# A change to a kernel

A Trainium2 kernel in raw Bass. Each change is traced through the code before it is run; then its result is given, and at the end why.

## The inputs

From the reference program:

~~~python
kernel_name = 'mk_macaron_d1_jaxref_r8_ea4a94'
~~~

The reference program's inputs, by name, type and shape:

~~~text
L0_attn_x: float32 [4, 1024, 128]
L0_attn_w_down_q: float32 [64, 128]
L0_attn_w_down_kv: float32 [64, 128]
L0_attn_w_up_q: float32 [1024, 64]
L0_attn_w_up_k: float32 [1024, 64]
L0_attn_w_up_v: float32 [1024, 64]
L0_attn_w_out: float32 [128, 1024]
L0_attn_ln_scale: float32 [128]
L0_attn_ln_bias: float32 [128]
L0_ffn_Wg: float32 [8, 128, 128]
L0_ffn_Wu: float32 [8, 128, 128]
L0_ffn_Wd: float32 [8, 128, 128]
L0_ffn_Wr: float32 [128, 8]
L0_ffn_temperature: float32 [1]
~~~

## The kernel

This version passes the check below. Parts that the changes do not touch are left out, as marked.

~~~python
from contextlib import ExitStack
import numpy as np
import concourse.bass as bass
from concourse import mybir
F32 = mybir.dt.float32
F16 = mybir.dt.float16
ALU = mybir.AluOpType
ACT = mybir.ActivationFunctionType
AX = mybir.AxisListType
B, S, D = 4, 1024, 128
H, DH = 16, 64
E, I = 8, 128
P = 128
T = B * S
NT = T // P
NQ = T // 512
TB = S // P
PAIRS = H // 2
UNITS = B * PAIRS
# ... lines 20 to 35 left out
def build(nc, x, wg, wu, wd, wr, temp, wdq, wdkv, wup_in, wuv, wo, lns, lnb, rope, out):
    with ExitStack() as ctx:
        def sb(name, shape, dt=F32):
            return ctx.enter_context(nc.sbuf_tensor(name, shape, dt))
        def sem(name):
            return ctx.enter_context(nc.semaphore(name))
        ps = ctx.enter_context(nc.psum_tensor("ps", [P, 8, 512], F32))
        xg = sb("xg", [P, B + 2, TB, D])
        xs = xg[:, 1:B + 1].rearrange("p b t d -> p (b t) d")
        ident = sb("ident", [P, P])
# ... lines 46 to 53 left out
        GT = (B + 2) * TB
# ... lines 55 to 57 left out
        rstd, nmr, rstd2, rr, nmrr, rstd_1 = (
            sb(n, [P, GT]) for n in ("rstd", "minus_mean_rstd", "rstd2", "rstd_both", "minus_mean_both", "rstd_plus_1"))
        in_sbuf = sb("chain_temporaries", [P, 8, GT])
        in_psum = ps[:, 4, 0:8 * GT].rearrange("p (c n) -> p c n", c=8)
        cq_t, ckv_t = xt_hi, xt_lo
        CV = 2 * DH + 1
        cv_all = sb("cv_all", [P, NT, CV], F16)
# ... lines 65 to 67 left out
        wdn = sb("w_down_twice", [P, 2, 2, DH])
        lnsb = sb("lnsb", [P, 2])
# ... lines 70 to 72 left out
        area_at = [0]
        def carve(n, dt=F32):
            words = n if dt is F32 else n // 2
            a = area[:, area_at[0]:area_at[0] + words]
            area_at[0] += words
            assert area_at[0] <= big, area_at
            return a if dt is F32 else a.bitcast(dt)
        FFN_WORDS, RING = 9 * 1024, 4
        area_at[0] = FFN_WORDS
# ... lines 82 to 96 left out
        split = [(st_r, wr_hi[:], wr_lo[:])] + [(st[n], *(t[:].rearrange("p e i -> p (e i)") for t in w_ffn[n]))
# ... lines 98 to 179 left out
        def chain(v, s, base):
            at = [0]
            def link(make, back=1):
                done = base + (at[0] + 1 - back)
# ... lines 184 to 188 left out
        def norm(v, g, groups, s_chain, base, s_done, home, twice=False):
            link, at = chain(v, s_chain, base)
            at_g = slice(g * TB, (g + groups) * TB)
            rt, nm, rt2, both, nmb, plus1, md = (t[:, at_g] for t in (rstd, nmr, rstd2, rr, nmrr, rstd_1, m_dif))
# ... lines 193 to 225 left out
        area_at[0] = 0
        qk = {n: carve(4 * S, F16).rearrange("p (u h n) -> p u h n", u=2, h=2) for n in ("Q1", "K1")}
        here, area_at[0] = area_at[0], big - (2 * 2 * S + TB * P)
# ... lines 229 to 242 left out
        area_at[0] = here
        p32_even = carve(2 * 1024).rearrange("p (s n) -> p s n", s=2)
# ... lines 245 to 249 left out
        rc = carve(4 * 512).rearrange("p (s c n) -> p s c n", s=2, c=2)
        r_hi = carve(12 * 512, F16).rearrange("p (b c n) -> p b c n", b=3, c=2)
        r_lo = carve(12 * 512, F16).rearrange("p (b c n) -> p b c n", b=3, c=2)
        cxt_hi = carve(S, F16).rearrange("p (t n) -> p t n", t=TB)
        cxt_lo = carve(S, F16).rearrange("p (t n) -> p t n", t=TB)
# ... lines 255 to 258 left out
        s_mf, s_mr = sem("misc_filled"), sem("misc_read")
        s_rc, s_rh, s_rl = sem("rotated_sum"), sem("rotated_hi"), sem("rotated_lo")
        s_sq, s_sk = ([[sem(f"{n}_stacked_{k}_{hd}") for hd in range(2)] for k in range(2)] for n in "qk")
        s_mm, s_mmz, s_mrow = sem("max_columns_done"), sem("max_columns_zeroed"), sem("max_row_stored")
        s_s, s_e32, s_e16, s_ea = sem("scores"), sem("exp_f32"), sem("exp_hi"), sem("exp_f32_in_place")
        s_pd, s_pp = sem("p_lo_dve"), sem("p_lo_pool")
        s_pv, s_rs, s_cx = sem("pv"), sem("row_sums_inverted"), sem("context")
        s_oh = sem("context_T_hi")
        def ffn(name):
# ... lines 268 to 283 left out
            first = name == "f1"
# ... lines 285 to 297 left out
            ROUTE_LINKS = 25
# ... lines 299 to 301 left out
            with nc.Block() as block:
                @block.sync
                def _(sp):
                    o_v = out.rearrange("(n p) d -> p n d", p=P)
                    def weights_to_all(i, t, k):
                        if k % E == 0:
                            sp.wait_ge(s_wo[k // E], 16 * (t + 1))
                        if i >= RING:
                            sp.wait_ge(s_gw, i - (RING - 1))
                        row = w_out[t, k // E, k % E, :].unsqueeze(0)
                        sp.dma_start(w_all[:, i % RING, :], row.broadcast_to([P, 512])).then_inc(s_wa[i % RING], 16)
                    def rows_out(t, a):
                        sp.wait_ge(s_wt, 2 * t + (a + 1))
                        sp.dma_start(w_out[t, a], w_rows[0:E, t % 2, a, :]).then_inc(s_wo[a], 16)
                    def write_out(n0, n1, added):
                        sp.wait_ge(s_y, added)
                        sp.dma_start(o_v[:, n0:n1, :], xs[:, n0:n1, :]).then_inc(s_out, 16)
                    def turn(t, last):
                        for k in range(16):
                            weights_to_all(t * 16 + k, t, k)
                            if not last and k >= 14:
                                rows_out(t + 1, k - 14)
                            if not first and t > 0 and k == 8:
                                write_out(TB * (t - 1), TB * t, 2 * t + 1)
                    if first:
                        load_sync(sp)
                    rows_out(0, 0)
                    rows_out(0, 1)
                    turns(turn)
                    if first:
                        sp.wait_ge(s_rope, 16)
                    else:
                        write_out(TB * (B - 1), TB * (B - 1) + 4, 2 * B)
                        write_out(TB * (B - 1) + 4, TB * B, 2 * B + 1)
                        sp.wait_ge(s_out, (B + 1) * 16)
                @block.tensor
                def _(pe):
                    def transpose(p, a):
                        pe.wait_ge(s_xn, 2 * p + (a + 1))
                        if a == 1:
                            pe.wait_ge(s_xlo, 2 * p + 1)
                        elif p > 0:
                            pe.wait_ge(s_y, 2 * p - 1)
                        for j in range(4):
                            last = nc.tensor.transpose(ps[:, 7, P * j:P * j + P], xn[:, a, j, :], ident[:])
                        last.then_inc(s_xT, 1)
                    def router(p):
                        pe.wait_ge(s_xlo, 2 * p + 2)
                        for j in range(TB):
                            cols = bass.ds(p * S + P * j, P)
# ... lines 352 to 365 left out
                    def gate_up(i, t, k):
                        e, b = k % E, k % 2
                        cols = bass.ds(t * S + 512 * (k // E), 512)
# ... lines 369 to 422 left out
                def _(act):
                    def normed(p, a):
                        act.wait_ge(s_rstd, min(p + 1, 3))
                        if p > 0:
                            act.wait_ge(s_xT, 2 * p + (a - 1))
                        for j in range(4):
                            n = 4 * a + j
                            xj = xg[:, bass.ds(p + 1, 1), n, :].rearrange("p b d -> p (b d)")
                            at_n = bass.ds((p + 1) * TB + n, 1)
                            last = nc.scalar.activation(xn[:, a, j, :], xj, ACT.Identity, scale=rstd[:, at_n], bias=nmr[:, at_n])
                        last.then_inc(s_xn, 1)
# ... lines 434 to 436 left out
                    def tanh_z(p):
                        act.wait_ge(s_zr, p + 1)
                        nc.scalar.activation(th, z, ACT.Tanh, scale=0.5).then_inc(s_th, 1)
                    def tanh_dist(p):
                        act.wait_ge(s_th, p + 1)
                        th_ = th.rearrange("p t e -> p (t e)")
                        for m, width in enumerate((0.1, 0.3)):
                            nc.scalar.activation(t01[:, m], th_, ACT.Tanh, scale=0.5 * 0.5 / width,
                                                 bias=tanh_bias[:, m:m + 1]).then_inc(s_tt, 1)
                        act.wait_ge(s_tt, 2 * p + 2)
                        nc.scalar.activation(abs01, t01, ACT.Abs, scale=0.5).then_inc(s_ex, 1)
                    def rows(p, a):
                        act.wait_ge(s_wr, 2 * p + (a + 1))
                        nc.scalar.copy(w_rows[0:E, p % 2, a, :], ps[0:E, 6, :]).then_inc(s_wt, 1)
                    def silu(i, t, k):
# ... lines 452 to 454 left out
                        nc.scalar.activation(gate[:, k % 2, :], ps[:, k % 2, :], ACT.Silu).then_inc(s_si, 1)
# ... lines 456 to 490 left out
                def _(pool):
                    def turn(t, last):
                        for k in range(16):
                            i = t * 16 + k
                            pool.wait_ge(s_si, i + 1)
                            pool.wait_ge(s_wa[i % RING], 16 * (i // RING + 1))
                            if i >= 2:
                                pool.wait_ge(s_hw, i - 1)
                            nc.gpsimd.tensor_tensor(gw[:, k % 2, :], gate[:, k % 2, :], w_all[:, i % RING, :],
                                                    ALU.mult).then_inc(s_gw, 1)
                            if first and k == 11:
                                up_low(pool, t)
                    if first:
                        identities(pool)
                    if first:
                        low_halves(pool)
                    turns(turn)
                @block.vector
                def _(v):
                    def lo(p, a):
                        v.wait_ge(s_xhi, 2 * p + (a + 1))
                        cols = bass.ds(p * S + 512 * a, 512)
                        nc.vector.tensor_tensor(xt_lo[:, cols], ps[:, 7, :], xt_hi[:, cols], ALU.subtract).then_inc(s_xlo, 1)
                    def logits(p):
                        v.wait_ge(s_z, p + 1)
                        nc.vector.tensor_scalar(z, ps[:, 7, 0:TB * E].rearrange("p (t e) -> p t e", e=E), rtemp[:, 0:1],
                                                None, ALU.mult).then_inc(s_zr, 1)
# ... lines 518 to 521 left out
                    def route(p):
                        link, at = chain(v, s_rc, p * ROUTE_LINKS)
# ... lines 524 to 527 left out
                        parts = []
                        def do(make, back=1):
                            parts.append(lambda: link(make, back))
                        parts.append(lambda: v.wait_ge(s_ex, p + 1))
# ... lines 532 to 534 left out
                        parts.append(lambda: v.wait_ge(s_zr, p + 1))
# ... lines 536 to 557 left out
                        def normalized():
                            assert at[0] == ROUTE_LINKS, at
                            v.wait_ge(s_rc, p * ROUTE_LINKS + ROUTE_LINKS)
                            tt(w, w, wide(r7), ALU.mult).then_inc(s_routed, 1)
                        return parts + [normalized]
                    def add_y(t, a):
# ... lines 564 to 566 left out
                        nc.vector.scalar_tensor_tensor(xq, y_, 0.5, xq, ALU.mult, ALU.add).then_inc(s_y, 1)
                    def turn(t, last):
# ... lines 569 to 572 left out
                        if not last:
                            between[3].append(lambda: lo(t + 1, 0))
                            between[5].append(lambda: lo(t + 1, 1))
                            after_[6].append(lambda: logits(t + 1))
                            jobs = [(route(t + 1), {k: 8 for k in range(7, 11)})]
                            if t == 0:
                                jobs.append((norm(v, 3, 2, s_ch, norm_at[0], s_rstd, in_psum)[0],
                                             {0: 4, 2: 4, 3: 4, 4: 4, 5: 4, 11: 5, 12: 5, 13: 5, 14: 5}))
                            for parts, n_after in jobs:
                                for k in range(16):
                                    for _ in range(n_after.get(k, 0)):
# ... lines 584 to 591 stand in the diff
                                after_[k] = []
                                if k == 1:
                                    after_[k].append(others.pop(0))
                                while mine or others:
                                    for some in (others, mine):
                                        if some:
                                            after_[k].append(some.pop(0))
                            assert not parts
                        if first and last:
                            for k in range(13):
                                after_[2 + k].append(lambda k=k: clear(v, k))
                        for k in range(16):
# ... lines 604 to 609 left out
                            nc.vector.tensor_tensor(hw[:, b, :], gw[:, b, :], ps[:, 2 + b, :], ALU.mult).then_inc(s_hw, 1)
# ... lines 611 to 615 left out
                    parts, at_ = norm(v, 1, 1, s_ch, 0, s_rstd, in_psum)
# ... lines 617 to 626 left out
                    nc.vector.memset(ps[:, 7, :], 0.0).then_inc(s_y0, 1)
# ... lines 628 to 630 left out
                    norm_parts, at_ = norm(v, 2, 1, s_ch, at_, s_rstd, in_psum)
# ... lines 632 to 635 left out
                    norm_parts = norm_parts[TB:]
                    while norm_parts or route_parts:
                        for parts in (route_parts, norm_parts):
                            if parts:
                                parts.pop(0)()
                    if first:
                        latent_out_low(v)
                        for c in (2, 3):
                            v.wait_ge(s_x[c], 16)
                    v.wait_ge(s_y0, 1)
                    turns(turn)
# ... lines 647 to 743 stand in the diff
        def tiles(kind, off, hd, *span):
            return [(kind, off, hd, i) for i in range(*span)]
# ... lines 746 to 757 stand in the diff
        def items(s, left):
            u = UNITS - 1 - left
            return [i for i in plan[s] if (2 * u + i[1] < CHUNKS if i[0] == "R" else i[1] <= left)]
        def read_by(item, left):
            return [i for s in range(STEPS) for i in items(s, left)].index(item) + 1
        def buffer_of(c):
            return ((c // 4) % 2, 2)[(c // 2) % 2], slice(512 * (c % 2), 512 * (c % 2) + 512)
        def rotation_read(c):
            if c < 7:
# ... lines 767 to 778 left out
        with nc.Block() as block:
            @block.tensor
            def _(pe):
                def misc(item, u, k, n, par, ot_read=None):
                    kind, off, hd, i = item
                    w, slot = u + off, (k + off) % 2
                    bank = ps[:, 6 + par, :]
                    if n >= 2:
                        pe.wait_ge(s_mr, n - 1)
# ... lines 788 to 793 stand in the diff
                        nc.tensor.matmul(bank, wup[:, which, 0, j0:j0 + P], src, start=True, stop=False)
                        last = nc.tensor.matmul(bank, wup[:, which, 1, j0:j0 + P], src, start=False, stop=True)
                    elif kind == "A":
                        if i == 0:
                            pe.wait_ge(s_sq[slot][hd], (w // 2 + 1) * 48)
                            pe.wait_ge(s_sk[slot][hd], (w // 2 + 1) * 48)
                        qt, kh = i // 2, i % 2
                        last = nc.tensor.matmul(bank, qk["Q1"][:, slot, hd, P * qt:P * qt + P],
                                                qk["K1"][:, slot, hd, 512 * kh:512 * kh + 512], start=True, stop=True)
                    elif kind == "M":
                        pe.wait_ge(s_mm, w * 2 + (hd + 1))
# ... lines 805 to 809 left out
                    else:
                        pe.wait_ge(s_oh, u * 2 + (i + 1))
                        pe.wait_ge(s_mr, ot_read[i])
# ... lines 813 to 818 left out
                def scores(u, k, s, kk):
                    hd, qh, kt = s // 8, (s // 4) % 2, 2 * (s % 4) + kk
                    if s % 8 == 0 and kk == 0:
                        pe.wait_ge(s_mrow, (u * 2 + (hd + 2)) * 16)
                    o = ps[:, 2 * (s % 2) + kk, :]
                    keys, qs = slice(P * kt, P * kt + P), slice(512 * qh, 512 * qh + 512)
                    nc.tensor.matmul(o, qk["K1"][:, k, hd, keys], qk["Q1"][:, k, hd, qs], start=True, stop=False)
                    return nc.tensor.matmul(o, qk["K2"][:, k, hd, keys], qk["Q2"][:, k, hd, qs], start=False, stop=True)
                def pv(u, k, s, kk):
                    kt = 2 * (s % 4) + kk
                    g = u * STEPS + s
                    latents = cv_all[:, (u // PAIRS) * TB + kt, :]
                    if kk == 0:
                        if s % 4 == 0:
                            pe.wait_ge(s_cx, u * 4 + (s // 4 + 1))
                        if g % 2 == 1:
                            pe.wait_ge(s_pd, (g + 1) // 2)
                        pe.wait_ge(s_pp, g + 1)
                    for j in range(4):
                        c = 512 * kk + P * j
                        o = ps[:, 4 + (s // 4) % 2, (DH + 1) * j:(DH + 1) * (j + 1)]
                        first = kt == 0 and j == 0
                        nc.tensor.matmul(o, p_hi[:, s % 4, c:c + P], latents[:, 0:DH + 1], start=first, stop=False,
                                         skip_group_check=True)
                        nc.tensor.matmul(o[:, 0:DH], p_hi[:, s % 4, c:c + P], latents[:, DH + 1:CV], start=False,
                                         stop=False, skip_group_check=True)
# ... lines 845 to 891 stand in the diff
                for m, item in enumerate(after):
                    misc(item, UNITS, 0, n + m, (n + m) % 2, [n + 1, n + 2])
            @block.vector
            def _(v):
                def misc(item, u, k, n, par):
                    kind, off, hd, i = item
                    w = u + off
                    bank = ps[:, 6 + par, :]
                    v.wait_ge(s_mf, n + 1)
                    if kind == "R":
# ... lines 902 to 906 left out
                        nc.vector.tensor_tensor(rb[:, c % 2, 1 - i, :], bank, sin, ALU.mult).then_inc(s_mr, 1)
                    elif kind == "A":
                        qt, kh = i // 2, i % 2
                        nc.vector.tensor_reduce(mx[:, hd, kh, qt:qt + 1], bank, AX.X, ALU.max).then_inc(s_mr, 1)
                        if i == 15:
                            v.wait_ge(s_mr, n + 1)
                            nc.vector.tensor_reduce(mm[:, hd, 0:8], mx[:, hd].rearrange("p k q -> p q k"), AX.X,
                                                    ALU.max).then_inc(s_mm, 1)
                    elif kind == "M":
                        if w > 0:
                            v.wait_ge(s_mrow, (w * 2 + hd) * 16)
# ... lines 918 to 970 stand in the diff
                    act.wait_ge(s_s, g + 1)
                    if g > 3:
                        act.wait_ge(s_pv, g - 3)
                    sc = ps[:, 2 * (s % 2):2 * (s % 2) + 2, :].rearrange("p b n -> p (b n)")
                    nc.scalar.activation(p_hi[:, s % 4, :], sc, ACT.Exp, scale=0.125).then_inc(s_e16, 1)
                    if s % 2 == 0:
                        nc.scalar.activation(p32_even[:, (s // 2) % 2, :], sc, ACT.Exp, scale=0.125).then_inc(s_e32, 1)
                    else:
                        nc.scalar.activation(p32_odd[:, (s // 2) % 2, :], ps[:, 3, :], ACT.Exp, scale=0.125).then_inc(s_e32, 1)
                        act.wait_ge(s_e16, g + 1)
                        nc.scalar.activation(ps[:, 2, :], ps[:, 2, :], ACT.Exp, scale=0.125).then_inc(s_ea, 1)
                def rot_hi(c):
                    act.wait_ge(s_rc, 2 * (c + 1))
                    group, kind = c // 4, (c // 2) % 2
                    if kind == 0 and group >= 2:
                        for done in s_sq[0] + s_sq[1]:
                            act.wait_ge(done, (group - 1) * 48)
                    if kind == 1 and group >= 1:
                        for done in s_sk[0] + s_sk[1]:
# ... lines 990 to 998 stand in the diff
                        if s + 1 < STEPS or left >= 1:
                            exps(u * STEPS + (s + 1), (s + 1) % STEPS)
                        if s in CASTS and 2 * u + CASTS[s] < CHUNKS:
                            rot_hi(2 * u + CASTS[s])
                run_units(prologue, unit)
            @block.gpsimd
            def _(pool):
                def low(g, s):
                    pool.wait_ge(s_e32, g + 1)
                    pool.wait_ge(s_e16, g + 1)
                    c0, src = (512, p32_odd) if s % 2 else (0, p32_even)
                    nc.gpsimd.tensor_tensor(p_lo[:, s % 4, c0:], src[:, (s // 2) % 2, :], p_hi[:, s % 4, c0:],
                                            ALU.subtract).then_inc(s_pp, 1)
                def rot_sum(c, i):
                    pool.wait_ge(s_mr, rotation_read(c))
                    if c >= 2:
                        pool.wait_ge(s_rl, 2 * (c - 1))
                    nc.gpsimd.tensor_tensor(rc[:, c % 2, i, :], ra[:, c % 2, i, :], rb[:, c % 2, i, :],
# ... lines 1017 to 1035 stand in the diff
                        for table, work in ((SUMS, rot_sum), (LOWS, rot_lo)):
                            if s in table and 2 * u + table[s][0] < CHUNKS:
                                work(2 * u + table[s][0], table[s][1])
                run_units(prologue, unit)
            @block.sync
            def _(sp):
                def stack(w, slot, hd, kind):
                    group, head = w // 2, 2 * (w % 2) + hd
                    sp.wait_ge(s_rh, 4 * group + 2 * kind + 2)
                    sp.wait_ge(s_rl, 2 * (4 * group + 2 * kind + 2))
                    b_ = buffer_of(4 * group + 2 * kind)[0]
# ... lines 1047 to 1051 left out
                    for name_, row, src in moves:
                        sp.dma_start(qk[name_][row:row + 64, slot, hd, :], src).then_inc((s_sq, s_sk)[kind][slot][hd], 16)
                def max_row(slot, hd, read):
                    sp.wait_ge(s_mr, read)
                    sp.dma_start(qk["Q2"][64:65, slot, hd, :], mt[0:8, hd, :]).then_inc(s_mrow, 16)
# ... lines 1057 to 1063 left out
                def unit(u, k, left, n, par):
                    max_row(k, 1, n + read_by(("M", 0, 1, 0), left))
                    if left >= 2:
                        sp.wait_ge(s_s, u * STEPS + 8)
# ... lines 1068 to 1072 left out
                    if left >= 2:
                        if u % 2 == 0:
                            stack(u + 2, k, 0, 1)
                        sp.wait_ge(s_s, (u + 1) * STEPS)
# ... lines 1077 to 1101 left out
~~~

## The check

Each version is built for the chip and then run in the instruction-level simulator with its race detector on. The run must end, and the outputs must be finite and agree with the reference within bounds. A version can fail by a data race, a semaphore race, a deadlock, NaN or inf, wrong values, a read of memory that it has not written, or a refusal by the build. The simulator fills memory that was never written with NaN and refuses most reads of bytes that still belong to an earlier tile. The race detector takes semaphore waits and drains, with what follows from them, as order. Queue order serves between TensorE's matmuls and transposes, except in the row-tile case below; on another engine it does not order a compute instruction's write after an earlier compute instruction's read, whatever the distance. It also counts as data races, when nothing orders them, two engines on one PSUM bank and 32-partition quadrant, reads included; two matmuls from different row tiles of one tiling mode into one bank and quadrant; and two Pool instructions in which different Q7 cores both read or both write the same 16 partitions, the cores being counted from each operand's start partition. A wait on an engine's compute instruction covers its earlier compute instructions. Most reads of SBUF or PSUM bytes last written under another tensor's name are refused, padding included.

## Change 1, to the kernel above

~~~diff
--- before.py
+++ after.py
@@ -584,8 +584,8 @@
                                         if parts:
                                             after_[k].append(parts.pop(0))
                                 assert not parts, len(parts)
-                        if first and t == 2:
-                            parts = norm(v, 1, 2, s_an, 0, s_ann, in_psum, True)[0]
+                        if first and t >= 2:
+                            parts, an_at[0] = norm(v, *((1, 2) if t == 2 else (3, 1)), s_an, an_at[0], s_ann, in_psum, True)
                             parts[0] = lambda stats=parts[0]: (v.wait_ge(s_y, 2 * t + 1), stats())
                             for k in range(1, 16):
                                 mine, others = [parts.pop(0) for _ in range(min(4, len(parts)))], after_[k]
@@ -647,97 +647,13 @@
                     add_y(B, 1)
         s_out = sem("out_written")
         s_an, s_ann = sem("attention_norm_chain"), sem("attention_norms")
-        NORM2_LINKS = 35
+        an_at = [0]
         ffn("f1")
-        area_at[0] = 0
-        yn = carve(2 * 512).rearrange("p (s j d) -> p s j d", s=2, j=4)
-        h32 = carve(2 * 512).rearrange("p (s n) -> p s n", s=2)
-        assert area_at[0] <= 2 * 2 * S
         s_yr, s_yn, s_yT = sem("y_residual"), sem("yn_done"), sem("yT_done")
         s_h32 = sem("h32_done")
         s_lat, s_lhi, s_llo = sem("latents_product"), sem("latents_hi"), sem("latents_lo")
-        with nc.Block() as block:
-            @block.vector
-            def _(v):
-                norm_parts = norm(v, B - 1, 2, s_an, 2 * TB + NORM2_LINKS, s_ann, in_sbuf, True)[0]
-                def some_norm(n):
-                    for f in norm_parts[:n]:
-                        f()
-                    del norm_parts[:n]
-                for q in range(NQ + 1):
-                    some_norm(12)
-                    if q < NQ:
-                        v.wait_ge(s_yn, q + 1)
-                        for n in range(4 * q, 4 * q + 4):
-                            nc.vector.tensor_scalar(xs[:, n, :], xs[:, n, :], rstd_1[:, TB + n:TB + n + 1], nmr[:, TB + n:TB + n + 1],
-                                                    ALU.mult, ALU.add).then_inc(s_yr, 1)
-                            some_norm(1)
-                    if q >= 1:
-                        p, cols, bank = q - 1, slice(512 * q - 512, 512 * q), 2 + 3 * ((q - 1) % 2)
-                        for k, dst in enumerate((cq_t, ckv_t)):
-                            v.wait_ge(s_lhi, 3 * p + k + 1)
-                            nc.vector.tensor_tensor(dst[64:128, cols], ps[64:128, bank + k, :], dst[64:128, cols],
-                                                    ALU.subtract).then_inc(s_llo, 1)
-                        v.wait_ge(s_lhi, 3 * p + 3)
-                        cvt = cv_all[:, 4 * p:4 * p + 4, :]
-                        nc.vector.tensor_tensor(cvt[:, :, DH + 1:CV], ps[:, bank + 2, 0:256].rearrange("p (t r) -> p t r", r=DH),
-                                                cvt[:, :, 0:DH], ALU.subtract).then_inc(s_llo, 1)
-            @block.scalar
-            def _(act):
-                def normed(q):
-                    if q >= 2:
-                        act.wait_ge(s_yT, q - 1)
-                    if q == NQ // 2:
-                        act.wait_ge(s_ann, 2)
-                    for j in range(4):
-                        n = 4 * q + j
-                        last = nc.scalar.activation(yn[:, q % 2, j, :], xs[:, n, :], ACT.Identity,
-                                                    scale=rr[:, TB + n:TB + n + 1], bias=nmrr[:, TB + n:TB + n + 1])
-                    last.then_inc(s_yn, 1)
-                def latents(q):
-                    cols, bank = slice(512 * q, 512 * q + 512), 2 + 3 * (q % 2)
-                    for k, dst in enumerate((cq_t, ckv_t)):
-                        act.wait_ge(s_lat, 3 * q + k + 1)
-                        nc.scalar.copy(dst[:, cols], ps[:, bank + k, :]).then_inc(s_lhi, 1)
-                    act.wait_ge(s_lat, 3 * q + 3)
-                    nc.scalar.copy(cv_all[:, 4 * q:4 * q + 4, 0:DH],
-                                   ps[:, bank + 2, 0:256].rearrange("p (t r) -> p t r", r=DH)).then_inc(s_lhi, 1)
-                normed(0)
-                for q in range(NQ):
-                    if q + 1 < NQ:
-                        normed(q + 1)
-                    act.wait_ge(s_yT, q + 1)
-                    if q >= 2:
-                        act.wait_ge(s_lat, 3 * (q - 1))
-                    nc.scalar.activation(h32[:, q % 2, :], ps[:, q % 2, :], ACT.Identity, scale=lnsb[:, 0:1],
-                                         bias=lnsb[:, 1:2]).then_inc(s_h32, 1)
-                    if q >= 1:
-                        latents(q - 1)
-                latents(NQ - 1)
-            @block.tensor
-            def _(pe):
-                def transposes(q):
-                    pe.wait_ge(s_yn, q + 1)
-                    if q >= 2:
-                        pe.wait_ge(s_h32, q - 1)
-                    for j in range(4):
-                        last = nc.tensor.transpose(ps[:, q % 2, P * j:P * j + P], yn[:, q % 2, j, :], ident[:])
-                    last.then_inc(s_yT, 1)
-                transposes(0)
-                for q in range(NQ):
-                    if q + 1 < NQ:
-                        transposes(q + 1)
-                    bank = 2 + 3 * (q % 2)
-                    pe.wait_ge(s_h32, q + 1)
-                    if q >= 2:
-                        pe.wait_ge(s_llo, 3 * (q - 1))
-                    for k in range(2):
-                        nc.tensor.matmul(ps[:, bank + k, :], wdn[:, k].rearrange("p r n -> p (r n)"), h32[:, q % 2, :],
-                                         start=True, stop=True).then_inc(s_lat, 1)
-                    for j in range(4):
-                        last = nc.tensor.matmul(ps[:, bank + 2, DH * j:DH * j + DH], h32[:, q % 2, P * j:P * j + P], wdn[:, 1, 0, :],
-                                                start=(j == 0), stop=True, skip_group_check=True)
-                    last.then_inc(s_lat, 1)
+        yn = p32_even[:, 0, :].rearrange("p (s j d) -> p s j d", s=2, j=4)
+        h32 = p32_even[:, 1, :].rearrange("p (s n) -> p s n", s=2)
         SUMS, CASTS, LOWS = {1: (6, 1), 7: (7, 0), 9: (7, 1), 15: (8, 0)}, {2: 6, 10: 7}, {3: (6, 0), 5: (6, 1), 11: (7, 0), 13: (7, 1)}
         CHUNKS = 4 * GROUPS
         STEPS = 16
@@ -746,12 +662,18 @@
         letters = {"a": tiles("A", 0, 1, 10, 16), "b": tiles("A", 1, 0, 16), "c": tiles("A", 1, 1, 10),
                    "r": [("R", n, 0, i) for n in (7, 8) for i in range(2)],
                    "T": tiles("OT", -1, 0, 2), "P": tiles("OP", -1, 0, 2), "m": tiles("M", 0, 1, 1), "n": tiles("M", 1, 0, 1)}
-        plan = {s: [letters[c].pop(0) for c in step] for s, step in enumerate(
-            "aa aaaa Tm Tbb r rPb Pbb bbbb bb bbbb bcn cccc r rcc cc c".split())}
+        of_letter = {c: list(tiles_) for c, tiles_ in letters.items()}
+        pe_order = ("axapayq apxaqay xTpqym pTxqryb xybpq rpbxqy bxPbpyqbP xpbybq bxbybpq bxbypbq bxcybpq pxncqcy rxcypq pcrxyq cxcpqy xcpcqcy").split()
+        dve_order = ("aaaL aSCaa TtLm Ttrb bL rbS bPbLbPC bb bbb LbbSb bCcbL ncc rc LcrS cc LCccc").split()
+        plan = {s: [letters[c].pop(0) for c in step if c not in "xypq"] for s, step in enumerate(pe_order)}
         assert not any(letters.values())
         letters = {"r": [("R", n, 0, i) for n in range(7) for i in range(2)], "a": tiles("A", 0, 0, 16), "m": tiles("M", 0, 0, 1),
                    "b": tiles("A", 0, 1, 10)}
-        before = [letters[c].pop(0) for c in "rrrrrrrrrraaaaaarraaaaaarraaaambbbbbbbbbb"]
+        pe_start = "ttltlrrrrtlrrrrtlaaaarrtlaaaarrtlaaaarrtaaaalmbbbbblSbbbbb"
+        dve_start = "NllrrrrNlrrrrNlaaaarrNlaaaarrlaaaarraaaalmbbbbblbbbbb"
+        act_start = "nnffnnhhxxccfnhccxfnhccxfnhxfnhxfhfhxx"
+        pool_start = "ssssoossoossoossoossoooos"
+        before = [letters[c].pop(0) for c in pe_start if c in letters]
         assert not any(letters.values())
         read_before = {item: n + 1 for n, item in enumerate(before)}
         after = [("OT", -1, 0, 0), ("OT", -1, 0, 1), ("OP", -1, 0, 0), ("OP", -1, 0, 1)]
@@ -788,6 +710,8 @@
                     if kind == "R":
                         c = 2 * u + off
                         kind_, half_ = (c // 2) % 2, c % 2
+                        if c < 7:
+                            pe.wait_ge(s_llo, 3 * half_ + kind_ + 1)
                         which = 2 * kind_ + i
                         j0, t0 = P * ((c // 4) % 4), S * (c // 16) + 512 * half_
                         src = (cq_t, ckv_t)[kind_][:, t0:t0 + 512]
@@ -845,47 +769,71 @@
                         last = nc.tensor.matmul(o, p_lo[:, s % 4, c:c + P], latents[:, 0:DH + 1], start=False,
                                                 stop=(kt == 7), skip_group_check=True)
                     return last
+                def transposes(q):
+                    pe.wait_ge(s_yn, q + 1)
+                    if q >= 1:
+                        pe.wait_ge(s_h32, q)
+                    for j in range(4):
+                        last = nc.tensor.transpose(ps[:, 0, P * j:P * j + P], yn[:, q % 2, j, :], ident[:])
+                    last.then_inc(s_yT, 1)
+                def latents(q):
+                    pe.wait_ge(s_h32, q + 1)
+                    if q >= 2:
+                        pe.wait_ge(s_llo, 3 * (q - 1))
+                    for k in range(2):
+                        nc.tensor.matmul(ps[:, 2 + 2 * k + q % 2, :], wdn[:, k].rearrange("p r n -> p (r n)"), h32[:, q % 2, :],
+                                         start=True, stop=True).then_inc(s_lat, 1)
+                    for j in range(4):
+                        at = 256 * (q % 2) + DH * j
+                        last = nc.tensor.matmul(ps[:, 1, at:at + DH], h32[:, q % 2, P * j:P * j + P], wdn[:, 1, 0, :],
+                                                start=(j == 0), stop=True, skip_group_check=True)
+                    last.then_inc(s_lat, 1)
                 def prologue():
-                    for n, item in enumerate(before):
-                        misc(item, 0, 0, n, n % 2)
-                        if n == len(before) - 6:
+                    todo, qt, ql = list(before), 0, 0
+                    for c in pe_start:
+                        if c == "t":
+                            transposes(qt)
+                            qt += 1
+                        elif c == "l":
+                            latents(ql)
+                            ql += 1
+                        elif c == "S":
+                            pe.wait_ge(s_llo, 3 * NQ)
                             for s in range(2):
                                 scores(0, 0, s, 0)
                                 scores(0, 0, s, 1).then_inc(s_s, 1)
+                        else:
+                            n = len(before) - len(todo)
+                            misc(todo.pop(0), 0, 0, n, n % 2)
+                    assert not todo and qt == NQ and ql == NQ
                 def unit(u, k, left, n, par):
                     ot_read = [n + read_by(("OT", -1, 0, i), left) for i in range(2)]
                     for s in range(STEPS):
                         g = u * STEPS + s
-                        work = []
+                        work = {}
                         if s + 2 < STEPS or left >= 1:
                             t, v_, k_ = ((s + 2), u, k) if s + 2 < STEPS else (s + 2 - STEPS, u + 1, 1 - k)
-                            def both_read(g=g):
+                            def first_half(t=t, v_=v_, k_=k_, g=g):
                                 pe.wait_ge(s_e16, g + 1)
                                 pe.wait_ge(s_e32, g + 1)
-                            def even_half0(t=t, v_=v_, k_=k_):
-                                both_read()
-                                scores(v_, k_, t, 0)
-                            def even_half1(t=t, v_=v_, k_=k_):
-                                scores(v_, k_, t, 1).then_inc(s_s, 1)
-                            def odd_half1(t=t, v_=v_, k_=k_):
-                                both_read()
-                                scores(v_, k_, t, 1)
-                            def odd_half0(t=t, v_=v_, k_=k_, g=g):
-                                pe.wait_ge(s_pd, (g + 1) // 2)
-                                scores(v_, k_, t, 0).then_inc(s_s, 1)
-                            work += [odd_half1, odd_half0] if s % 2 else [even_half0, even_half1]
+                                scores(v_, k_, t, t % 2)
+                            def second_half(t=t, v_=v_, k_=k_, g=g):
+                                if t % 2:
+                                    pe.wait_ge(s_pd, (g + 1) // 2)
+                                scores(v_, k_, t, 1 - t % 2).then_inc(s_s, 1)
+                            work["x"], work["y"] = first_half, second_half
                         if g > 0:
                             u_, k_, s_ = (u, k, s - 1) if s > 0 else (u - 1, 1 - k, STEPS - 1)
-                            work += [lambda u_=u_, k_=k_, s_=s_: pv(u_, k_, s_, 0),
-                                     lambda u_=u_, k_=k_, s_=s_: pv(u_, k_, s_, 1).then_inc(s_pv, 1)]
+                            work["p"] = lambda u_=u_, k_=k_, s_=s_: pv(u_, k_, s_, 0)
+                            work["q"] = lambda u_=u_, k_=k_, s_=s_: pv(u_, k_, s_, 1).then_inc(s_pv, 1)
                         todo = items(s, left)
-                        todo = list(todo)
-                        for c in "wiwiwiwiii":
-                            if c == "i" and todo:
+                        for c in pe_order[s]:
+                            if c in work:
+                                work[c]()
+                            elif todo and todo[0] in of_letter.get(c, ()):
                                 misc(todo.pop(0), u, k, n, par, ot_read)
                                 n, par = n + 1, 1 - par
-                            if c == "w" and work:
-                                work.pop(0)()
+                        assert not todo
                 n = run_units(prologue, unit)
                 pv(UNITS - 1, (UNITS - 1) % 2, STEPS - 1, 0)
                 pv(UNITS - 1, (UNITS - 1) % 2, STEPS - 1, 1).then_inc(s_pv, 1)
@@ -918,53 +866,86 @@
                         nc.vector.tensor_scalar(mt[0:8, hd, :], bank[0:8, 0:P], 1.0 / MAX_SCALE, None, ALU.mult).then_inc(s_mr, 1)
                     elif kind == "OT":
                         c_ = slice(4 * i, 4 * i + 4)
-                        both = bank.rearrange("p (t n) -> p t n", t=4)
-                        nc.vector.tensor_copy(cxt_hi[:, c_, :], both).then_inc(s_oh, 1)
-                        v.wait_ge(s_oh, u * 2 + (i + 1))
-                        nc.vector.tensor_tensor(cxt_lo[:, c_, :], both, cxt_hi[:, c_, :], ALU.subtract).then_inc(s_mr, 1)
+                        nc.vector.tensor_copy(cxt_hi[:, c_, :], bank.rearrange("p (t n) -> p t n", t=4)).then_inc(s_oh, 1)
                     else:
                         grp = (u + (off + PAIRS)) // PAIRS
                         xo = xg[:, bass.ds(grp, 1), 4 * i:4 * i + 4, :].rearrange("p b t d -> p (b t) d")
                         nc.vector.tensor_tensor(xo, xo, bank.rearrange("p (t d) -> p t d", d=D), ALU.add).then_inc(s_mr, 1)
+                def context_low(item, u, par):
+                    i = item[3]
+                    c_ = slice(4 * i, 4 * i + 4)
+                    v.wait_ge(s_oh, u * 2 + (i + 1))
+                    nc.vector.tensor_tensor(cxt_lo[:, c_, :], ps[:, 6 + par, :].rearrange("p (t n) -> p t n", t=4), cxt_hi[:, c_, :],
+                                            ALU.subtract).then_inc(s_mr, 1)
                 def low(g, s):
                     v.wait_ge(s_ea, (g + 1) // 2)
                     v.wait_ge(s_e16, g + 1)
                     nc.vector.tensor_tensor(p_lo[:, s % 4, 0:512], ps[:, 2, :], p_hi[:, s % 4, 0:512],
                                             ALU.subtract).then_inc(s_pd, 1)
+                def latents_low(q):
+                    cols = slice(512 * q, 512 * q + 512)
+                    for k, dst in enumerate((cq_t, ckv_t)):
+                        v.wait_ge(s_lhi, 3 * q + k + 1)
+                        nc.vector.tensor_tensor(dst[64:128, cols], ps[64:128, 2 + 2 * k + q % 2, :], dst[64:128, cols],
+                                                ALU.subtract).then_inc(s_llo, 1)
+                    v.wait_ge(s_lhi, 3 * q + 3)
+                    cvt = cv_all[:, 4 * q:4 * q + 4, :]
+                    both = ps[:, 1, 256 * (q % 2):256 * (q % 2) + 256].rearrange("p (t r) -> p t r", r=DH)
+                    nc.vector.tensor_tensor(cvt[:, :, DH + 1:CV], both, cvt[:, :, 0:DH], ALU.subtract).then_inc(s_llo, 1)
                 def prologue():
                     v.sem_inc(s_cx, 2)
-                    for n, item in enumerate(before):
-                        misc(item, 0, 0, n, n % 2)
-                        if n % 2 == 1 and 3 <= n < 11:
-                            c = (n - 3) // 2
-                            v.wait_ge(s_rh, c + 1)
-                            b_, h_ = buffer_of(c)
-                            nc.vector.tensor_tensor(r_lo[:, b_, :, h_], rc[:, c % 2], r_hi[:, b_, :, h_], ALU.subtract).then_inc(s_rl, 2)
-                def context(u, grp):
-                    hd, qh = grp // 2, grp % 2
+                    norm_parts = norm(v, B, 1, s_an, an_at[0], s_ann, in_sbuf, True)[0]
+                    todo, ql = list(before), 0
+                    for c in dve_start:
+                        if c == "N":
+                            for part in norm_parts[:11]:
+                                part()
+                            del norm_parts[:11]
+                        elif c == "l":
+                            latents_low(ql)
+                            ql += 1
+                        else:
+                            n = len(before) - len(todo)
+                            misc(todo.pop(0), 0, 0, n, n % 2)
+                    assert not todo and ql == NQ and not norm_parts
+                def row_sums(u, grp):
                     o = ps[:, 4 + grp % 2, 0:4 * (DH + 1)].rearrange("p (t r) -> p t r", r=DH + 1)
                     v.wait_ge(s_pv, u * STEPS + (4 * grp + 4))
                     v.wait_ge(s_cx, u * 4 + (grp + 2))
                     nc.vector.reciprocal(rsum, o[:, :, DH]).then_inc(s_rs, 1)
+                def context(u, grp):
+                    hd, qh = grp // 2, grp % 2
+                    o = ps[:, 4 + grp % 2, 0:4 * (DH + 1)].rearrange("p (t r) -> p t r", r=DH + 1)
                     v.wait_ge(s_rs, u * 4 + (grp + 1))
                     nc.vector.tensor_tensor(cx[:, 4 * qh:4 * qh + 4, DH * hd:DH * hd + DH], o[:, :, 0:DH],
                                             rsum.unsqueeze(2).broadcast_to([P, 4, DH]), ALU.mult).then_inc(s_cx, 1)
                 def unit(u, k, left, n, par):
                     for s in range(STEPS):
                         todo = items(s, left)
-                        for m, item in enumerate(todo):
-                            misc(item, u, k, n, par)
-                            n, par = n + 1, 1 - par
-                            if s % 2 == 0 and m == min(1, len(todo) - 1):
-                                low(u * STEPS + (s + 1), s + 1)
-                        if s % 2 == 0 and not todo:
-                            low(u * STEPS + (s + 1), s + 1)
-                        if s % 4 == 0 and (u > 0 or s > 0):
-                            context(u, s // 4 - 1) if s > 0 else context(u - 1, 3)
+                        grp = (u, s // 4 - 1) if s > 3 else (u - 1, 3)
+                        for c in dve_order[s]:
+                            if c == "L":
+                                low(u * STEPS + (s + 1 - s % 2), s + 1 - s % 2)
+                            elif c == "S":
+                                if u > 0 or s > 3:
+                                    row_sums(*grp)
+                            elif c == "C":
+                                if u > 0 or s > 3:
+                                    context(*grp)
+                            elif c == "t":
+                                context_low(converted, u, 1 - par)
+                            elif todo and todo[0] in of_letter.get(c, ()):
+                                converted = todo.pop(0)
+                                misc(converted, u, k, n, par)
+                                n, par = n + 1, 1 - par
+                        assert not todo
                 n = run_units(prologue, unit)
+                row_sums(UNITS - 1, 3)
                 context(UNITS - 1, 3)
                 for m, item in enumerate(after):
                     misc(item, UNITS, 0, n + m, (n + m) % 2)
+                    if item[0] == "OT":
+                        context_low(item, UNITS, (n + m) % 2)
             @block.scalar
             def _(act):
                 def exps(g, s):
@@ -990,9 +971,41 @@
                             act.wait_ge(done, group * 48)
                     b_, h_ = buffer_of(c)
                     nc.scalar.copy(r_hi[:, b_, :, h_], rc[:, c % 2]).then_inc(s_rh, 1)
+                def normed(q):
+                    if q >= 2:
+                        act.wait_ge(s_yT, q - 1)
+                    if q == NQ - 2:
+                        act.wait_ge(s_ann, 3)
+                    for j in range(4):
+                        n = 4 * q + j
+                        last = nc.scalar.activation(yn[:, q % 2, j, :], xs[:, n, :], ACT.Identity,
+                                                    scale=rr[:, TB + n:TB + n + 1], bias=nmrr[:, TB + n:TB + n + 1])
+                    last.then_inc(s_yn, 1)
+                def residual(q):
+                    act.wait_ge(s_yn, q + 1)
+                    for n in range(4 * q, 4 * q + 4):
+                        nc.scalar.activation(xs[:, n, :], xs[:, n, :], ACT.Identity, scale=rstd_1[:, TB + n:TB + n + 1],
+                                             bias=nmr[:, TB + n:TB + n + 1]).then_inc(s_yr, 1)
+                def affine(q):
+                    act.wait_ge(s_yT, q + 1)
+                    if q >= 2:
+                        act.wait_ge(s_lat, 3 * (q - 1))
+                    nc.scalar.activation(h32[:, q % 2, :], ps[:, 0, :], ACT.Identity, scale=lnsb[:, 0:1],
+                                         bias=lnsb[:, 1:2]).then_inc(s_h32, 1)
+                def latents_high(q):
+                    cols = slice(512 * q, 512 * q + 512)
+                    for k, dst in enumerate((cq_t, ckv_t)):
+                        act.wait_ge(s_lat, 3 * q + k + 1)
+                        nc.scalar.copy(dst[:, cols], ps[:, 2 + 2 * k + q % 2, :]).then_inc(s_lhi, 1)
+                    act.wait_ge(s_lat, 3 * q + 3)
+                    both = ps[:, 1, 256 * (q % 2):256 * (q % 2) + 256].rearrange("p (t r) -> p t r", r=DH)
+                    nc.scalar.copy(cv_all[:, 4 * q:4 * q + 4, 0:DH], both).then_inc(s_lhi, 1)
                 def prologue():
-                    for c in range(6):
-                        rot_hi(c)
+                    done = dict.fromkeys("nxfhc", 0)
+                    for c in act_start:
+                        {"n": normed, "x": residual, "f": affine, "h": latents_high, "c": rot_hi}[c](done[c])
+                        done[c] += 1
+                    assert [done[c] for c in "nxfhc"] == [NQ, NQ, NQ, NQ, 6]
                     exps(0, 0)
                 def unit(u, k, left, n, par):
                     for s in range(STEPS):
@@ -1017,19 +1030,15 @@
                                             (ALU.subtract, ALU.add)[i]).then_inc(s_rc, 1)
                 def rot_lo(c, i):
                     pool.wait_ge(s_rh, c + 1)
-                    if c == 4:
-                        pool.wait_ge(s_rl, 2 * c)
                     b_, h_ = buffer_of(c)
                     nc.gpsimd.tensor_tensor(r_lo[:, b_, i, h_], rc[:, c % 2, i, :], r_hi[:, b_, i, h_],
                                             ALU.subtract).then_inc(s_rl, 1)
                 def prologue():
-                    for c in range(6):
-                        for i in range(2):
-                            rot_sum(c, i)
-                        if c >= 4:
-                            for i in range(2):
-                                rot_lo(c, i)
-                    rot_sum(6, 0)
+                    done = dict.fromkeys("so", 0)
+                    for c in pool_start:
+                        {"s": rot_sum, "o": rot_lo}[c](done[c] // 2, done[c] % 2)
+                        done[c] += 1
+                    assert [done[c] for c in "so"] == [13, 12]
                 def unit(u, k, left, n, par):
                     for s in range(STEPS):
                         low(u * STEPS + s, s)
~~~

### Trace

1. The hunks in order.
 - FFN turn: the attention norm now runs at t == 2 for groups 1, 2 and at t == 3 for group 3. It touches `s_an`, `s_ann`, `an_at` and PSUM bank 4.
 - The separate latents block is removed. `yn` and `h32` become views of `p32_even[:, 0]` and `p32_even[:, 1]`.
 - The order strings `pe_order`, `dve_order`, `pe_start`, `dve_start`, `act_start` and `pool_start` are new.
 - PE: chunks c < 7 wait on `s_llo`. `transposes` uses bank 0; `latents` uses banks 2/3, 4/5 and halves of bank 1. The prologue and unit are driven by strings.
 - DVE: `context_low`, `latents_low`, `row_sums`, and a prologue with the last norm.
 - ACT: `normed`, `residual`, `affine`, `latents_high` and `rot_hi` follow `act_start`.
 - Pool: every `rot_lo` runs here, the prologue's in `pool_start` order.

2. Norm counts. At t = 3 the first part waits `s_y` >= 7. `write_out` at turn t uses 2t+1 for batch t-1, so 7 covers batch 2, which is group 3. The groups go (1,2), (3,1), (B,1), giving `s_ann` 1, 2, 3. `normed(6)` waits for 3, and q = 6, 7 are batch 3. The bases chain through `an_at[0]`. The body of `norm` is left out, so its 44-part total (4 `N` times 11) cannot be checked. The counts that can be seen close.

3. Do the new views fit and stay safe? `yn` is 2·4·128 = 1024 words and `h32` is 2·512 = 1024 words; each matches one slot of `p32_even`. The first overwrite is `exps(0, 0)`. It waits on `s_s`, raised by PE at `S`, after all of PE's transposes and latents in PE order. `yn` and `h32` are dead by then, which closes this.

4. Bank 1 at the start. PE runs t0 t1 l0 t2 l1. `latents(1)` waits `s_h32` >= 2, raised by `affine(1)`, and has no `s_llo` wait since q < 2. It then writes bank 1 columns 256:512. ACT runs n0 n1 f0 f1 n2 n3 h0 h1, and h0 reads bank 1 columns 0:256 after `s_lat` >= 3. Does anything order h0's read against l1's write? f1 comes before h0 on ACT, and n3's wait `s_yT` >= 2 covers only t1. No printed wait orders the two. The Trainium skill's PSUM page says accesses by two engines collide per bank and quadrant even at disjoint columns. DVE `latents_low(0)` against ACT h1 on bank 1 is open in the same way. From q = 2 on, f(q) follows h(q-1) on ACT, and the `s_mr` waits of PE's items cover DVE's lower-half reads. This is a real ordering hole at q = 0, 1. Whether the accesses meet in time depends on the schedule.

5. First trips of the prologue, for progress.
 - PE: t0 t1 l0 t2 l1, then `rrrr` (chunks 0, 1), needing `s_llo` 1 and 4.
 - ACT: h0 and h1 feed DVE l0 and l1, giving `s_llo` = 6. DVE then does chunks 0 and 1.
 - Pool sums them. ACT x0 x1 c0 c1 wait `s_rc` 2 and 4, which are reached.
 - ACT f2 raises `s_h32` to 3. PE t3 waits for 3 and passes, l2 follows, then `rrrr` (chunks 2, 3).
 - ACT n4 h2 c2 c3 proceed. This trip closes.

6. Middle trip. The third ACT group is `x f n h c c`: x2, f3, n5, h3, c4, c5. After f3, `s_h32` = 4.
 - PE t4 waits `s_h32` >= 4 and passes. l3 waits `s_llo` >= 6 and passes. Then `aaaa` and `rr` for chunk 4.
 - R items issued so far are 4+4+2 = 10, chunks 0 to 4 only. Next is t5, then l4, `aaaa`, and only then `rr` for chunk 5.
 - t5 executes `if q >= 1: pe.wait_ge(s_h32, q)`, so it needs 5, which is f4.
 - f4 stands after c4 and c5 in `act_start` ("...xfnhccxfnh...").

7. Can c5 pass before f4? `rot_hi(5)` executes `act.wait_ge(s_rc, 2 * (c + 1))`, which is 12. `rot_sum` raises `s_rc` by 1, two per chunk, so 12 needs `rot_sum(5, 1)`. That waits `s_mr` for `rotation_read(5)`. Its body is left out, but the sum reads `ra` and `rb` of chunk 5, written only by chunk 5's R items on DVE. Those wait `s_mf`, raised by PE's R items for chunk 5, which stand behind t5. The ring is ACT c5, Pool sum 5, DVE R5, PE R5, PE t5, ACT f4, and f4 queues behind c5.

8. Does DVE offer another way round? `dve_start` is N l0 l1 rrrr N l2 rrrr N l3 aaaa rr N l4 aaaa rr. Its chunk 5 items stand behind l4, which waits `s_lhi` >= 13, the first copy of h4. On ACT, h4 also follows c5. This is a second ring, ACT c5 to DVE l4 to ACT h4, and it does not depend on PE's order.

9. Recount of the letters. `act_start` has f0 f1, then f2, then f3 before the third `cc`; the c's before each f are 0, 0, 2 (f2), 4 (f3), 6 (f4). Its assert wants six c's and eight each of n, x, f, h, and these hold, so the build accepts the order. `pool_start` has 13 `s` and 12 `o`, matching its assert. `pe_start` has eight t and eight l. The asserts count trips and do not test order.

10. Remaining places, briefly. `rot_lo` raises `s_rl` by 1 per half, two per chunk, as `stack` expects with 2·(…). The unit's `second_half` waits `s_pd` before bank 2 is rewritten for odd t, as the removed `odd_half0` did. For DVE "t", `context_low(converted, u, 1 - par)` recovers the bank of the item just done.

11. Weighing. Two faults stand. The bank 1 overlap at q = 0, 1 is earlier in the program and unordered, but the engines meet there only on some timings. The circular wait at `rot_hi(5)` is certain on every schedule: two independent rings close on it, and no later instruction can raise `s_h32` to 5 or `s_lhi` to 13. The forecast is that the prologue stops with ACT at c5, PE at t5 and DVE at l4. A data race on bank 1 is the alternative if it is reported first.

Verdict before the run: it deadlocks (chance of passing: 4 in 100).

### Result

The version failed with a data race.

~~~text
PsumBankConflict: PSUM bank conflict (core 0): Activation READ(ps) and the earlier PE WRITE(ps) both use PSUM bank 1, partitions 0-31, and nothing orders them: the earlier instruction is PE instruction #840 and engine Activation is only synchronized with PE instructions through #830.
Prior Instruction I-2810 :  PE Matmult out=[dt.float32@ps_set+960:[[4096, 128], [1, 64]]] in=[dt.float32@w_down_twice_set+128:[[256, 128], [1, 64]], dt.float32@area_set+6016:[[30720, 128], [1, 128]]] start_tensor_calc=False stop_tensor_calc=True tile_size=(128, 128) tile_position=(0, 0)  update:S[latents_product]++1
Current Instruction I-28450 : ACT TensorCopy wait:S[latents_product]>=3 out=[dt.float16@cv_all_set:[[4128, 128], [129, 4], [1, 64]]] in=[dt.float32@ps_set+512:[[4096, 128], [1, 256]]]  update:S[latents_hi]++1
~~~

## Trying a fix

Step 4 names it: `ps_set+960` is column 448 of bank 1, `latents(1)`'s last write (PE #840); ACT's read at +512, `latents_high(0)`, is synchronized only through #830. PE must await `latents_low(q - 1)`. Steps 7, 8 hold for c5; Pool's s4 before o3 closes another ring.

~~~diff
--- before.py
+++ after.py
@@ -672,6 +672,6 @@
         pe_start = "ttltlrrrrtlrrrrtlaaaarrtlaaaarrtlaaaarrtaaaalmbbbbblSbbbbb"
         dve_start = "NllrrrrNlrrrrNlaaaarrNlaaaarrlaaaarraaaalmbbbbblbbbbb"
-        act_start = "nnffnnhhxxccfnhccxfnhccxfnhxfnhxfhfhxx"
-        pool_start = "ssssoossoossoossoossoooos"
+        act_start = "nnffnnhhxxccfnhccxfnhcxfnhcxfnhxfhfhxx"
+        pool_start = "ssssoossoossoooossssoooos"
         before = [letters[c].pop(0) for c in pe_start if c in letters]
         assert not any(letters.values())
@@ -779,6 +779,6 @@
                 def latents(q):
                     pe.wait_ge(s_h32, q + 1)
-                    if q >= 2:
-                        pe.wait_ge(s_llo, 3 * (q - 1))
+                    if q >= 1:
+                        pe.wait_ge(s_llo, 3 * q)
                     for k in range(2):
                         nc.tensor.matmul(ps[:, 2 + 2 * k + q % 2, :], wdn[:, k].rearrange("p r n -> p (r n)"), h32[:, q % 2, :],
~~~

Count 3q covers every reader of bank 1, and `latents_low(q - 1)` always precedes `latents(q)` without needing it. Moving c5 behind h4 frees f4. Moving o3 before s4 raises `s_rl` to 8, which the key stack needs before the first `aaaa`, itself ahead of chunk 4. The counts stay 6, 13 and 12. The risk is a left-out wait in the sync prologue or in the R items, or a later race hidden so far. Chance of passing: 72 in 100.

The patched version passed the check.

The run confirms the three edits together, simulated and not run on a chip; neither the wait nor either reordered string was tested alone. The wait cures the bank 1 fault, but with more order than needed: at q = 1 it also holds back the two matmuls into banks 3 and 5, which share no bank with `latents_low(0)`'s reads of banks 2 and 4, and so gives up that overlap. Naming Pool's ring rests partly on `rotation_read` and on the sync prologue, both left out; the rings at c5 rest partly on `rotation_read` too.

## Why change 1 failed

The check wants order between two engines by bank and quadrant, not by column. The removed block alternated banks 4 and 7 for this product, so its `q >= 2` wait sufficed there. Change 1 put the product into the two halves of bank 1 and kept that wait.

Pool's ring has its own rule: a queue must not hold what a wait needs behind the waiter. The first A item needs `s_sk` at 48, `stack` for that needs `s_rl` at 8, and o3 supplies the eighth. The sum s4 stood before o3 and reads chunk 4, whose R items follow that A item on PE.

A chip is exposed too. The PSUM page reports `PSUM_COLLISION`, status 1004 and wrong reads when two engines meet in a bank and quadrant, even at disjoint columns. Whether these two meet in time was not run.

The trace in hindsight. Step 11 went wrong. Step 4 found this pair, but left it with "Whether the accesses meet in time depends on the schedule", and step 11 put the ring first as "certain on every schedule". The assumption was that the race needs a timed overlap, while the check's rule is about order. `act_start` has `latents_high(0)` long before c5, so the unordered pair is met before any engine stalls.

The ring of steps 6 to 8 recounts correctly, but step 6 let PE pass the first `aaaa` without tracing the stack that it waits for, and step 9 only counted `pool_start`. As far as the printed lines show, Pool's ring would have closed first, with PE at that `aaaa` and not at t5, ACT at c4 and not at c5, and DVE at its first A item and not at l4. No run reached either ring.

Step 4's other pair, `latents_low(0)` against `latents_high(1)` on bank 1, was also unordered. The added wait removes it.

To carry over. When a change packs two buffers that used separate PSUM banks into halves of one bank, check every cross-engine pair by bank and quadrant from the first trip. Rank an unordered pair met early above a deadlock that later instructions reach. Trace each order string against the waits of the other engines, since counts do not test order.
